# A change to a kernel

A Trainium2 kernel in raw Bass. Each change is traced through the code before it is run; then its result is given, and at the end why.

## The inputs

From the reference program:

~~~python
kernel_name = 'mk_seq_postln_d1_jaxref_r8_f4a712'
_drawn_inputs = setup_inputs
def setup_inputs(seed: int=0):
    np.random.seed(seed)
    _w = jnp.asarray
    def _L0_attn_setup():
        import jax, jax.numpy as jnp
        import numpy as np
        B, T, DM = (2, 256, 128)
        DH = 128
        NH = DM // DH
        ROTARY_BASE = 10000.0
        def fractional_rope(x, base):
            dh = x.shape[-1]
            rot, skip = jnp.split(x, 2, axis=-1)
            width = rot.shape[-1]
            half = width // 2
            t = rot.shape[-2]
            positions = jnp.arange(t)[:, None]
            dims = jnp.arange(half)
            ang_freqs = jnp.power(base, -dims / half)[None, :]
            radians = positions * ang_freqs
            cos = jnp.cos(radians).astype(x.dtype)
            sin = jnp.sin(radians).astype(x.dtype)
            even, odd = jnp.split(rot, 2, axis=-1)
            r_even = even * cos - odd * sin
            r_odd = even * sin + odd * cos
            return jnp.concatenate([r_even, r_odd, skip], axis=-1)
        key = jax.random.key(seed)
        ks = jax.random.split(key, 5)
        scale = (1.0 / DM) ** 0.5
        x = jax.random.normal(ks[0], (B, T, DM), dtype=jnp.float32)
        wq = jax.random.normal(ks[1], (NH, DM, DH), dtype=jnp.float32) * scale
        wk = jax.random.normal(ks[2], (NH, DM, DH), dtype=jnp.float32) * scale
        wv = jax.random.normal(ks[3], (NH, DM, DH), dtype=jnp.float32) * scale
        wo = jax.random.normal(ks[4], (NH * DH, DM), dtype=jnp.float32) * (1.0 / (NH * DH)) ** 0.5
        return {'x': x, 'wq': wq, 'wk': wk, 'wv': wv, 'wo': wo}
    _L0_attn_in = _L0_attn_setup()
    def _L0_ffn_setup():
        import jax, jax.numpy as jnp
        import numpy as np
        def _binarize(w):
            alpha = jax.lax.stop_gradient(jnp.mean(jnp.abs(w), axis=1, keepdims=True))
            bw = alpha * jnp.sign(w)
            return w + jax.lax.stop_gradient(bw - w)
        key = jax.random.key(seed)
        k1, k2, k3, k4, k5 = jax.random.split(key, 5)
        D, H = (128, 512)
        x = jax.random.normal(k1, (64, 196, D), dtype=jnp.float32)
        w1 = jax.random.normal(k2, (H, D), dtype=jnp.float32) * 0.02
        b1 = jax.random.normal(k3, (H,), dtype=jnp.float32) * 0.02
        w2 = jax.random.normal(k4, (D, H), dtype=jnp.float32) * 0.02
        b2 = jax.random.normal(k5, (D,), dtype=jnp.float32) * 0.02
        return {'x': x, 'w1': w1, 'b1': b1, 'w2': w2, 'b2': b2}
    _L0_ffn_in = _L0_ffn_setup()
    _d = {'L0_attn_x': _L0_attn_in['x'], 'L0_attn_wq': _L0_attn_in['wq'], 'L0_attn_wk': _L0_attn_in['wk'], 'L0_attn_wv': _L0_attn_in['wv'], 'L0_attn_wo': _L0_attn_in['wo'], 'L0_ffn_w1': _L0_ffn_in['w1'], 'L0_ffn_b1': _L0_ffn_in['b1'], 'L0_ffn_w2': _L0_ffn_in['w2'], 'L0_ffn_b2': _L0_ffn_in['b2']}
    _x0 = _d['L0_attn_x']
    _d['L0_attn_x'] = jax.random.normal(jax.random.fold_in(jax.random.key(seed), 1), (8, 1024, 128), dtype=_x0.dtype)
    del _x0
    return _d
def setup_inputs(seed=0):
    import zlib
    import numpy as np
    out = dict(_drawn_inputs(seed))
    spreads = {}
    factors = {'L0_attn_wq': 6.157, 'L0_attn_wk': 6.087, 'L0_ffn_b1': 8.0, 'L0_ffn_b2': 2.786}
    for name, (base, spread) in spreads.items():
        noise = np.random.default_rng([zlib.crc32(name.encode()), seed]).standard_normal(out[name].shape)
        drawn = base * np.exp(spread * noise) if base else spread * noise
        out[name] = jnp.asarray(drawn.astype(out[name].dtype))
    for name, factor in factors.items():
        out[name] = (out[name] * factor).astype(out[name].dtype)
    return out
~~~

## The kernel

This version passes the check below.

~~~python
import numpy as np
import concourse.bass as bass
from concourse import mybir
from contextlib import ExitStack
F32 = mybir.dt.float32
F32R = mybir.dt.float32r
BF16 = mybir.dt.bfloat16
ALU = mybir.AluOpType
ACT = mybir.ActivationFunctionType
AX = mybir.AxisListType
LN_EPS = 1e-5
MASKED = -1e30
def attention_ffn_kernel(nc, x, wq, wk, wv, wo, w1, b1, w2, b2, cos_t, sin_t, out):
    B, T, D = x.shape
    H = w1.shape[0]
    P = 128
    NT = T // P
    NF = H // P
    BANK = 512
    TG = BANK // P
    NG = NT // TG
    ROT = D // 2
    BLK = 32
    NB = P // BLK
    QK = 2 * D
    GROUPS = (range(0, 4), range(4, NT))
    SPOT = {r: (g, r * (r + 1) // 2 - rows[0] * (rows[0] + 1) // 2) for g, rows in enumerate(GROUPS) for r in rows}
    SQUARES = [sum(r + 1 for r in rows) for rows in GROUPS]
    GROUP_IN = 16 * NB * NB
    LN_STEPS = 8
    LN2_STEPS = 9
    ctx = ExitStack()
    with ctx:
        def sb(name, shape, dt=F32):
            return ctx.enter_context(nc.sbuf_tensor(name, shape, dt))
        def sem(name):
            return ctx.enter_context(nc.semaphore(name))
        ident = sb("ident", [P, P])
        ident_bf = sb("ident_bf", [P, P], BF16)
        mask_bf = sb("mask_bf", [P, P], BF16)
        minus_half = sb("minus_half", [P, NT])
        cos_sb = sb("cos_sb", [P, NT, 2, ROT])
        sin_sb = sb("sin_sb", [P, NT, 2, ROT])
        w_hi = sb("w_hi", [P, QK], F32R)
        w_lo = sb("w_lo", [P, QK], F32R)
        wvo = sb("wvo", [P, D])
        sgn1T = sb("sgn1T", [P, NF, P], F32R)
        sgn2T = sb("sgn2T", [P, NF, D], F32R)
        sum1 = sb("sum1", [P, NF])
        sum2 = sb("sum2", [P, 1])
        alpha1 = sb("alpha1", [P, NF])
        alpha2 = sb("alpha2", [P, 1])
        b1_sb = sb("b1_sb", [P, NF])
        b2_sb = sb("b2_sb", [P, 1])
        xq = sb("xq", [P, T])
        xT = sb("xT", [P, T])
        xT_hi = sb("xT_hi", [P, T], F32R)
        xT_lo = sb("xT_lo", [P, T], F32R)
        rot_cos = sb("rot_cos", [P, NG, TG, 2, ROT])
        rot_sin = sb("rot_sin", [P, NG, TG, 2, ROT])
        tok = sb("tok", [P, NT, QK])
        qkT_hi = sb("qkT_hi", [P, 2, T], F32R)
        qkT_lo = sb("qkT_lo", [P, 2, T], F32R)
        xa = [sb(f"xa{i}", [P, NT, D]) for i in range(2)]
        negmax = sb("negmax", [P, NT])
        rowsum = sb("rowsum", [P, NT])
        rinv = sb("rinv", [P, NT])
        prob = [sb(f"prob{i}", [P, n * P]) for i, n in enumerate((7, 8, 6))]
        turned = [sb(f"turned{g}", [P, NB, n, BLK]) for g, n in enumerate(SQUARES)]
        probT = [sb(f"probT{g}", [P, NB, n, BLK]) for g, n in enumerate(SQUARES)]
        pxT = sb("pxT", [P, NT, P])
        res1 = sb("res1", [P, NT, D])
        stat1 = sb("stat1", [P, NT, 6])
        ln1 = sb("ln1", [P, LN_STEPS, NT])
        x1 = [sb(f"x1_{i}", [P, NT, D]) for i in range(2)]
        x1T_hi = sb("x1T_hi", [P, T], F32R)
        x1T_lo = sb("x1T_lo", [P, T], F32R)
        hid = sb("hid", [P, NF, T])
        hid_hi = sb("hid_hi", [P, NF, T], F32R)
        hid_lo = sb("hid_lo", [P, NF, T], F32R)
        yT = sb("yT", [P, T])
        res2 = [sb(f"res2_{i}", [P, NT, D]) for i in range(2)]
        stat2 = sb("stat2", [P, NT, 6])
        ln2 = sb("ln2", [P, LN_STEPS, NT])
        neg1 = hid[:, 0, 0:H].rearrange("p (f d) -> p f d", d=D)
        neg2 = hid[:, 0, H:2 * H]
        sgn1 = hid[:, 1, 0:H].rearrange("p (f d) -> p f d", d=D)
        sgn2 = hid[:, 1, H:2 * H]
        w1_sb = hid[:, 2, 0:H].rearrange("p (f d) -> p f d", d=D)
        wv_sb, wvT, wo_sb = (hid[:, 2, H + i * D:H + (i + 1) * D] for i in range(3))
        w2_sb = hid[:, 3, 0:H]
        w_raw = hid[:, 3, H:H + 2 * D]
        pairs = [ctx.enter_context(nc.psum_tensor(f"pair{i}", [P, 2 * BANK], F32)) for i in range(3)]
        banks = [ctx.enter_context(nc.psum_tensor(f"bank{i}", [P, BANK], F32)) for i in range(2)]
        pair_of, bank_of = {}, {}
        s_wvo_in, s_wqk_in, s_table_in, s_ffn_in = sem("s_wvo_in"), sem("s_wqk_in"), sem("s_table_in"), sem("s_ffn_in")
        s_xq_in = sem("s_xq_in")
        s_xa_in, s_stored = ([sem(f"{n}{i}") for i in range(2)] for n in ("s_xa_in", "s_stored"))
        s_probT_in = [sem(f"s_probT_in{g}") for g in range(len(GROUPS))]
        s_const, s_prep, s_prep_pe, s_sums = sem("s_const"), sem("s_prep"), sem("s_prep_pe"), sem("s_sums")
        s_wqk, s_wvo, s_weights = sem("s_wqk"), sem("s_wvo"), sem("s_weights")
        def sems(name, n):
            return [sem(f"{name}{i}") for i in range(n)]
        s_qk, s_qkT, s_score, s_px, s_attn = (
            sems("s_qk", NG), sems("s_qkT", 4), sems("s_score", NT), sems("s_px", NT), sems("s_attn", NG))
        s_x1T, s_up, s_down, s_yTok = sems("s_x1T", NG), sems("s_up", NF), sems("s_down", NG), sems("s_yTok", NG)
        s_xT_hi, s_tok, s_qkT_hi, s_exp, s_pxT = (
            sems("s_xT_hi", NG), sems("s_tok", NG), sems("s_qkT_hi", 4), sems("s_exp", NT), sems("s_pxT", NG))
        s_x1T_hi, s_gelu, s_hid_hi, s_yT = sems("s_x1T_hi", NG), sems("s_gelu", NF), sems("s_hid_hi", NF), sems("s_yT", NG)
        s_xT, s_rot_mul, s_qkT_lo, s_max, s_turned = (
            sems("s_xT", NG), sems("s_rot_mul", NG), sems("s_qkT_lo", 4), sems("s_max", NT), sems("s_turned", NT))
        s_rinv, s_res1, s_stat1, s_x1, s_x1T_lo = (
            sems("s_rinv", NG), sems("s_res1", NT), sems("s_stat1", NG), sems("s_x1", NG), sems("s_x1T_lo", NG))
        s_res2, s_stat2, s_y = sems("s_res2", NG), sem("s_stat2"), sem("s_y")
        s_xT_lo, s_rot_add, s_hid_lo, s_ln1, s_ln2 = (
            sems("s_xT_lo", NG), sems("s_rot_add", NG), sems("s_hid_lo", NF), sems("s_ln1", NG), sem("s_ln2"))
        def half(h):
            return slice(h * BANK, (h + 1) * BANK)
        def tiles(h):
            return range(TG * h, TG * (h + 1))
        def live(c):
            return 0 <= c < B
        block = ctx.enter_context(nc.Block())
        @block.sync
        def _(sp):
            def stripe(c, n):
                return (xq[n * BLK:(n + 1) * BLK, :].rearrange("j (m i) -> j m i", i=BLK),
                        x[c].rearrange("(m j) d -> j m d", j=BLK)[:, :, n * BLK:(n + 1) * BLK])
            sp.dma_start(w_raw[:, 0:D], wq[0]).then_inc(s_wqk_in, 16)
            sp.dma_start(w_raw[:, D:2 * D], wk[0]).then_inc(s_wqk_in, 16)
            for n in (0, 1):
                sp.dma_start(*stripe(0, n)).then_inc(s_xq_in, 16)
            sp.dma_start(wv_sb, wv[0]).then_inc(s_wvo_in, 16)
            sp.dma_start(wo_sb, wo).then_inc(s_wvo_in, 16)
            sp.dma_start(cos_sb[:, :, :, :], cos_t).then_inc(s_table_in, 16)
            sp.dma_start(sin_sb[:, :, :, :], sin_t).then_inc(s_table_in, 16)
            sp.dma_start(w1_sb, w1.rearrange("(p f) d -> p f d", f=NF)).then_inc(s_ffn_in, 16)
            sp.dma_start(w2_sb, w2).then_inc(s_ffn_in, 16)
            sp.dma_start(b1_sb[:, :], b1.rearrange("(p f) -> p f", f=NF)).then_inc(s_ffn_in, 16)
            sp.dma_start(b2_sb[:, :], b2.rearrange("(p a) -> p a", a=1)).then_inc(s_ffn_in, 16)
            def stripes(c):
                sp.wait_ge(s_xT[0], c)
                sp.wait_ge(s_xT[1], c)
                for n in range(NB):
                    sp.dma_start(*stripe(c, n)).then_inc(s_xq_in, 16)
            def tokens(c):
                if c > 1:
                    sp.wait_ge(s_res1[NT - 1], c - 1)
                sp.dma_start(xa[c % 2][:, :, :], x[c].rearrange("(n p) d -> p n d", p=P)).then_inc(s_xa_in[c % 2], 16)
            def carry(g, c):
                sp.wait_ge(s_turned[GROUPS[g][-1]], c + 1)
                if c > 0:
                    sp.wait_ge(s_px[GROUPS[g][-1]], c)
                for n in range(NB):
                    for k in range(NB):
                        sp.dma_start(probT[g][k * BLK:(k + 1) * BLK, n, :, :],
                                     turned[g][n * BLK:(n + 1) * BLK, k, :, :]).then_inc(s_probT_in[g], 16)
            def store(c):
                sp.wait_ge(s_y, c + 1)
                sp.dma_start(out[c].rearrange("(n p) d -> p n d", p=P), res2[c % 2][:, :, :]).then_inc(s_stored[c % 2], 16)
            def step(b):
                if live(b - 3):
                    tokens(b - 3)
                    carry(0, b - 3)
                if 0 < b < B:
                    stripes(b)
                if live(b - 8):
                    store(b - 8)
                if live(b - 3):
                    carry(1, b - 3)
            for b in range(B + 8):
                step(b)
            sp.wait_ge(s_stored[0], 16 * (B // 2))
            sp.wait_ge(s_stored[1], 16 * (B // 2))
        @block.gpsimd
        def _(pool):
            pool.memset(ident[:, :], 0.0).then_inc(s_const, 1)
            pool.memset(ident_bf[:, :], 0.0).then_inc(s_const, 1)
            pool.memset(mask_bf[:, :], 0.0).then_inc(s_const, 1)
            pool.memset(minus_half[:, :], -0.5).then_inc(s_const, 1)
            pool.wait_ge(s_const, 4)
            for m in (ident, ident_bf):
                pool.affine_select(out=m[:, :], in_=m[:, :], compare_op=ALU.not_equal, fill=1.0,
                                   base=0, pattern=[[-1, P]], channel_multiplier=1).then_inc(s_const, 1)
            pool.affine_select(out=mask_bf[:, :], in_=mask_bf[:, :], compare_op=ALU.is_ge, fill=MASKED,
                               base=0, pattern=[[-1, P]], channel_multiplier=1).then_inc(s_const, 1)
            def norm_factors(stat, ln, ts, done, before, sign):
                def after(n):
                    pool.wait_ge(done, before + n)
                mean_e, m2_e, mean_o, m2_o = (stat[:, ts, j] for j in (1, 2, 4, 5))
                total, diff, mean, semi, m2, part, square, rstd = (ln[:, j, ts] for j in range(8))
                pool.tensor_tensor(total, mean_e, mean_o, ALU.add).then_inc(done, 1)
                pool.tensor_tensor(diff, mean_e, mean_o, ALU.subtract).then_inc(done, 1)
                pool.tensor_tensor(m2, m2_e, m2_o, ALU.add).then_inc(done, 1)
                after(2)
                pool.tensor_scalar(ln[:, 2:4, ts], ln[:, 0:2, ts], 0.5 * sign, None, ALU.mult).then_inc(done, 1)
                after(3)
                pool.tensor_scalar(part, m2, 1.0 / D, LN_EPS, ALU.mult, ALU.add).then_inc(done, 1)
                after(4)
                pool.tensor_tensor(square, semi, semi, ALU.mult).then_inc(done, 1)
                after(6)
                pool.tensor_tensor(part, part, square, ALU.add).then_inc(done, 1)
                after(7)
                pool.tensor_tensor(rstd, part, minus_half[:, ts], ALU.pow).then_inc(done, 1)
            def xT_low(h, c):
                pool.wait_ge(s_xT_hi[h], c + 1)
                if c > 0:
                    pool.wait_ge(s_qk[h], c)
                pool.tensor_tensor(xT_lo[:, half(h)], xT[:, half(h)], xT_hi[:, half(h)].bitcast(F32),
                                   ALU.subtract).then_inc(s_xT_lo[h], 1)
            def rotation_sum(h, c):
                pool.wait_ge(s_tok[h], c + 1)
                four = tok[:, TG * h:TG * (h + 1), :].rearrange("p n (j d) -> p n j d", d=D)
                pool.tensor_tensor(four[:, :, :, 0:ROT], rot_cos[:, h, :, :, :], rot_sin[:, h, :, :, :],
                                   ALU.add).then_inc(s_rot_add[h], 1)
            def first_factors(h, c):
                pool.wait_ge(s_stat1[h], c + 1)
                norm_factors(stat1, ln1, slice(TG * h, TG * (h + 1)), s_ln1[h], LN_STEPS * c, 1.0)
            def second_factors(c):
                pool.wait_ge(s_stat2, c + 1)
                if c > 0:
                    pool.wait_ge(s_y, c)
                norm_factors(stat2, ln2, slice(0, NT), s_ln2, LN2_STEPS * c, -1.0)
                pool.wait_ge(s_ln2, LN2_STEPS * c + LN_STEPS)
                pool.tensor_tensor(ln2[:, 6, :], ln2[:, 2, :], ln2[:, 7, :], ALU.mult).then_inc(s_ln2, 1)
            def hidden_low(j, c):
                pool.wait_ge(s_hid_hi[j], c + 1)
                if c > 0:
                    pool.wait_ge(s_down[NG - 1], c)
                pool.tensor_tensor(hid_lo[:, j, :], hid[:, j, :], hid_hi[:, j, :].bitcast(F32),
                                   ALU.subtract).then_inc(s_hid_lo[j], 1)
            def step(b):
                if live(b - 4):
                    first_factors(0, b - 4)
                if live(b - 2):
                    rotation_sum(1, b - 2)
                if live(b - 7):
                    second_factors(b - 7)
                if live(b - 1):
                    xT_low(1, b - 1)
                if live(b - 4):
                    first_factors(1, b - 4)
                if live(b - 5):
                    hidden_low(0, b - 5)
                    hidden_low(1, b - 5)
                if live(b - 1):
                    rotation_sum(0, b - 1)
                if live(b):
                    xT_low(0, b)
                if live(b - 5):
                    hidden_low(2, b - 5)
                    hidden_low(3, b - 5)
            for b in range(B + 7):
                step(b)
        @block.tensor
        def _(pe):
            pe.wait_ge(s_const, 7)
            def setup_turn_wv():
                pe.wait_ge(s_wvo_in, 32)
                pe.transpose(banks[1][:, 0:P], wv_sb, ident[:, :]).then_inc(s_prep_pe, 1)
            def setup_wvo():
                pe.wait_ge(s_prep, 1)
                pe.matmul(banks[1][:, P:P + D], wvT, wo_sb, start=True, stop=True).then_inc(s_prep_pe, 1)
            def wait_freed(task, i, c):
                if task == "score":
                    pe.wait_ge(s_exp[i], c + 1)
                if task == "qk":
                    pe.wait_ge(s_tok[i], c + 1)
                if task == "up":
                    pe.wait_ge(s_gelu[i], c + 1)
                if task == "px":
                    pe.wait_ge(s_pxT[i], c + 1)
                if task == "attn":
                    pe.wait_ge(s_res1[TG * i + TG - 1], c + 1)
                if task == "down":
                    pe.wait_ge(s_yT[i], c + 1)
                if task == "qkT":
                    pe.wait_ge(s_qkT_lo[i], c + 1)
                if task == "x1T":
                    pe.wait_ge(s_x1T_lo[i], c + 1)
                if task == "sgn":
                    pe.wait_ge(s_weights, 1)
                if task == "yTok":
                    pe.wait_ge(s_res2[i], c + 1)
            def next_pair(*task):
                pair_of[task] = pairs[len(pair_of) % len(pairs)]
                if len(pair_of) > len(pairs):
                    wait_freed(*list(pair_of)[-1 - len(pairs)])
                return pair_of[task]
            def next_bank(*task):
                bank_of[task] = banks[len(bank_of) % len(banks)]
                if len(bank_of) > len(banks):
                    wait_freed(*list(bank_of)[-1 - len(banks)])
                return bank_of[task]
            def setup_turn_sgn1():
                pe.wait_ge(s_prep, 3)
                dst = next_bank("sgn", 0, 0)
                for f in range(NF):
                    ins = pe.transpose(dst[:, f * P:(f + 1) * P], sgn1[:, f, :], ident[:, :])
                ins.then_inc(s_prep_pe, 1)
            def setup_turn_sgn2():
                pe.wait_ge(s_prep, 4)
                dst = next_bank("sgn", 1, 0)
                blocks = sgn2.rearrange("d (p f) -> d f p", f=NF)
                for f in range(NF):
                    ins = pe.transpose(dst[:, f * P:(f + 1) * P], blocks[:, f, :], ident[:, :])
                ins.then_inc(s_prep_pe, 1)
            def scores(r, c):
                for n in (0, 1) if r < TG else (2, 3):
                    pe.wait_ge(s_qkT_lo[n], c + 1)
                dst = next_pair("score", r, c)
                me = slice(r * P, (r + 1) * P)
                parts = [(qkT_hi, qkT_hi), (qkT_hi, qkT_lo), (qkT_lo, qkT_hi)]
                for lo in range(0, (r + 1) * P, BANK):
                    hi = min(lo + BANK, (r + 1) * P)
                    diagonal = hi == (r + 1) * P
                    for n, (qp, kp) in enumerate(parts):
                        ins = pe.matmul(dst[:, lo:hi], qp[:, 0, me], kp[:, 1, lo:hi],
                                        start=n == 0, stop=n == 2 and not diagonal)
                    if diagonal:
                        ins = pe.matmul(dst[:, hi - P:hi], ident_bf[:, :], mask_bf[:, :], start=False, stop=True)
                ins.then_inc(s_score[r], 1)
            def weigh(r, c):
                g, spot = SPOT[r]
                if r == 0:
                    pe.wait_ge(s_xa_in[c % 2], 16 * (c // 2 + 1))
                if r == GROUPS[g][0]:
                    pe.wait_ge(s_probT_in[g], GROUP_IN * (c + 1))
                if r % TG == 0:
                    next_bank("px", r // TG, c)
                me = slice((r % TG) * P, (r % TG + 1) * P)
                for j in range(r + 1):
                    ins = pe.matmul(bank_of["px", r // TG, c][:, me], xa[c % 2][:, j, :], probT[g][:, :, spot + j, :],
                                    start=j == 0, stop=j == r)
                ins.then_inc(s_px[r], 1)
            def project_out(h, c):
                if c == 0 and h == 0:
                    pe.wait_ge(s_prep, 2)
                pe.wait_ge(s_pxT[h], c + 1)
                dst = next_bank("attn", h, c)
                for t in range(TG):
                    ins = pe.matmul(dst[:, t * D:(t + 1) * D], pxT[:, TG * h + t, :], wvo[:, :], start=True, stop=True)
                ins.then_inc(s_attn[h], 1)
            def turn_x1(h, c):
                pe.wait_ge(s_x1[h], c + 1)
                dst = next_bank("x1T", h, c)
                for t in range(TG):
                    ins = pe.transpose(dst[:, t * P:(t + 1) * P], x1[c % 2][:, TG * h + t, :], ident[:, :])
                ins.then_inc(s_x1T[h], 1)
            def up(j, c):
                if c == 0 and j == 0:
                    pe.wait_ge(s_weights, 1)
                if j == 0:
                    pe.wait_ge(s_x1T_lo[0], c + 1)
                    pe.wait_ge(s_x1T_lo[1], c + 1)
                dst = next_pair("up", j, c)
                for h in range(NG):
                    pe.matmul(dst[:, half(h)], sgn1T[:, j, :], x1T_hi[:, half(h)], start=True, stop=False)
                    ins = pe.matmul(dst[:, half(h)], sgn1T[:, j, :], x1T_lo[:, half(h)], start=False, stop=True)
                ins.then_inc(s_up[j], 1)
            def project(h, c):
                pe.wait_ge(s_xT_lo[h], c + 1)
                if c == 0 and h == 0:
                    pe.wait_ge(s_wqk, 2)
                dst = next_pair("qk", h, c)
                for n in range(TG):
                    me = slice((TG * h + n) * P, (TG * h + n + 1) * P)
                    cols = slice(n * QK, (n + 1) * QK)
                    pe.matmul(dst[:, cols], xT_hi[:, me], w_hi[:, :], start=True, stop=False)
                    pe.matmul(dst[:, cols], xT_hi[:, me], w_lo[:, :], start=False, stop=False)
                    ins = pe.matmul(dst[:, cols], xT_lo[:, me], w_hi[:, :], start=False, stop=True)
                ins.then_inc(s_qk[h], 1)
            def turn_qk(n, c):
                pe.wait_ge(s_rot_add[n // 2], c + 1)
                dst = next_bank("qkT", n, c)
                for t in range(TG):
                    ins = pe.transpose(dst[:, t * P:(t + 1) * P],
                                       tok[:, TG * (n // 2) + t, (n % 2) * D:(n % 2 + 1) * D], ident[:, :])
                ins.then_inc(s_qkT[n], 1)
            def down(h, c):
                dst = next_bank("down", h, c)
                for j in range(NF):
                    pe.wait_ge(s_hid_lo[j], c + 1)
                    pe.matmul(dst[:, :], sgn2T[:, j, :], hid_hi[:, j, half(h)], start=j == 0, stop=False)
                    ins = pe.matmul(dst[:, :], sgn2T[:, j, :], hid_lo[:, j, half(h)], start=False, stop=j == NF - 1)
                ins.then_inc(s_down[h], 1)
            def turn_y(h, c):
                pe.wait_ge(s_yT[h], c + 1)
                dst = next_bank("yTok", h, c)
                for t in range(TG):
                    me = slice((TG * h + t) * P, (TG * h + t + 1) * P)
                    ins = pe.transpose(dst[:, t * P:(t + 1) * P], yT[:, me], ident[:, :])
                ins.then_inc(s_yTok[h], 1)
            setup_turn_wv()
            setup_wvo()
            def step(b):
                if live(b - 1):
                    turn_qk(0, b - 1)
                if live(b - 3):
                    weigh(4, b - 3)
                    weigh(5, b - 3)
                    weigh(6, b - 3)
                    weigh(7, b - 3)
                if live(b - 1):
                    turn_qk(1, b - 1)
                if live(b - 4):
                    up(0, b - 4)
                    up(1, b - 4)
                if live(b - 3):
                    project_out(1, b - 3)
                if live(b - 5):
                    down(0, b - 5)
                if live(b - 1):
                    turn_qk(2, b - 1)
                    scores(0, b - 1)
                    scores(1, b - 1)
                    scores(2, b - 1)
                if live(b - 5):
                    down(1, b - 5)
                if live(b - 1):
                    turn_qk(3, b - 1)
                if live(b - 4):
                    up(2, b - 4)
                if live(b):
                    project(0, b)
                if live(b - 5):
                    turn_y(0, b - 5)
                if live(b - 4):
                    up(3, b - 4)
                if live(b - 2):
                    weigh(0, b - 2)
                if b - 1 == 0:
                    setup_turn_sgn1()
                if live(b - 2):
                    weigh(1, b - 2)
                    weigh(2, b - 2)
                if live(b - 5):
                    turn_y(1, b - 5)
                if live(b - 1):
                    scores(3, b - 1)
                if live(b - 2):
                    weigh(3, b - 2)
                if live(b - 1):
                    scores(4, b - 1)
                if live(b - 2):
                    project_out(0, b - 2)
                if b - 1 == 0:
                    setup_turn_sgn2()
                if live(b - 1):
                    scores(5, b - 1)
                if live(b - 3):
                    turn_x1(0, b - 3)
                if live(b - 1):
                    scores(6, b - 1)
                    scores(7, b - 1)
                if live(b - 3):
                    turn_x1(1, b - 3)
                if live(b):
                    project(1, b)
            for b in range(B + 5):
                step(b)
        @block.scalar
        def _(act):
            for n in (2, 3):
                act.dma_start(xq[n * BLK:(n + 1) * BLK, :].rearrange("j (m i) -> j m i", i=BLK),
                              x[0].rearrange("(m j) d -> j m d", j=BLK)[:, :, n * BLK:(n + 1) * BLK]
                              ).then_inc(s_xq_in, 16)
            def exponentials(r, c):
                act.wait_ge(s_max[r], c + 1)
                if c > 0 and r % TG == 0:
                    act.wait_ge(s_rinv[r // TG], c)
                if r >= 3:
                    act.wait_ge(s_turned[r - 3], c + 1)
                elif c > 0:
                    act.wait_ge(s_turned[(6, 7, 5)[r]], c)
                act.activation(prob[r % 3][:, 0:(r + 1) * P], pair_of["score", r, c][:, 0:(r + 1) * P], ACT.Exp,
                               bias=negmax[:, r:r + 1], accum_out=rowsum[:, r:r + 1]).then_inc(s_exp[r], 1)
            def xT_high(h, c):
                act.wait_ge(s_xT[h], c + 1)
                if c > 0:
                    act.wait_ge(s_qk[h], c)
                act.activation(xT_hi[:, half(h)], xT[:, half(h)], ACT.Copy).then_inc(s_xT_hi[h], 1)
            def tok_copy(h, c):
                act.wait_ge(s_rot_mul[h], c + 1)
                if c > 0:
                    act.wait_ge(s_qkT[2 * h + 1], c)
                act.activation(tok[:, TG * h:TG * (h + 1), :].rearrange("p n c -> p (n c)"), pair_of["qk", h, c][:, :],
                               ACT.Copy).then_inc(s_tok[h], 1)
            def pxT_copy(h, c):
                act.wait_ge(s_px[TG * h + TG - 1], c + 1)
                if c > 0:
                    act.wait_ge(s_attn[h], c)
                act.activation(pxT[:, TG * h:TG * (h + 1), :].rearrange("p n c -> p (n c)"), bank_of["px", h, c][:, :],
                               ACT.Copy).then_inc(s_pxT[h], 1)
            def qkT_high(n, c):
                act.wait_ge(s_qkT[n], c + 1)
                if c > 0 and n == 0:
                    act.wait_ge(s_score[NT - 1], c)
                act.activation(qkT_hi[:, n % 2, half(n // 2)], bank_of["qkT", n, c][:, :], ACT.Copy).then_inc(s_qkT_hi[n], 1)
            def x1T_high(h, c):
                act.wait_ge(s_x1T[h], c + 1)
                act.activation(x1T_hi[:, half(h)], bank_of["x1T", h, c][:, :], ACT.Copy).then_inc(s_x1T_hi[h], 1)
            def gelu(j, c):
                act.wait_ge(s_up[j], c + 1)
                if c > 0:
                    act.wait_ge(s_hid_lo[j], c)
                act.activation(hid[:, j, :], pair_of["up", j, c][:, :], ACT.Gelu, bias=b1_sb[:, j:j + 1],
                               scale=alpha1[:, j:j + 1]).then_inc(s_gelu[j], 1)
            def hidden_high(j, c):
                act.wait_ge(s_gelu[j], c + 1)
                if c > 0:
                    act.wait_ge(s_down[NG - 1], c)
                act.activation(hid_hi[:, j, :], hid[:, j, :], ACT.Copy).then_inc(s_hid_hi[j], 1)
            def y_half(h, c):
                act.wait_ge(s_down[h], c + 1)
                if c > 0:
                    act.wait_ge(s_yTok[h], c)
                act.activation(yT[:, half(h)], bank_of["down", h, c][:, :], ACT.Identity, bias=b2_sb[:, 0:1],
                               scale=alpha2[:, 0:1]).then_inc(s_yT[h], 1)
            def second_norm(t, c):
                if t == 0:
                    act.wait_ge(s_ln2, LN2_STEPS * (c + 1))
                ins = act.activation(res2[c % 2][:, t, :], res2[c % 2][:, t, :], ACT.Identity, bias=ln2[:, 6, t:t + 1],
                                     scale=ln2[:, 7, t:t + 1])
                if t == NT - 1:
                    ins.then_inc(s_y, 1)
            def step(b):
                if live(b - 3):
                    exponentials(6, b - 3)
                if live(b - 8):
                    second_norm(2, b - 8)
                    second_norm(3, b - 8)
                if live(b - 2):
                    tok_copy(1, b - 2)
                    qkT_high(0, b - 2)
                if live(b - 8):
                    second_norm(4, b - 8)
                if live(b - 3):
                    exponentials(7, b - 3)
                if live(b - 8):
                    second_norm(5, b - 8)
                    second_norm(6, b - 8)
                if live(b - 4):
                    pxT_copy(1, b - 4)
                if live(b - 2):
                    qkT_high(1, b - 2)
                if live(b - 1):
                    xT_high(1, b - 1)
                if live(b - 8):
                    second_norm(7, b - 8)
                if live(b - 5):
                    gelu(0, b - 5)
                    gelu(1, b - 5)
                if live(b - 6):
                    y_half(0, b - 6)
                if live(b - 2):
                    qkT_high(2, b - 2)
                    exponentials(0, b - 2)
                    exponentials(1, b - 2)
                if live(b - 7):
                    second_norm(0, b - 7)
                if live(b - 6):
                    y_half(1, b - 6)
                if live(b - 2):
                    qkT_high(3, b - 2)
                    exponentials(2, b - 2)
                if live(b - 5):
                    hidden_high(0, b - 5)
                    gelu(2, b - 5)
                if live(b - 1):
                    tok_copy(0, b - 1)
                if live(b - 5):
                    gelu(3, b - 5)
                if live(b - 3):
                    pxT_copy(0, b - 3)
                if live(b - 2):
                    exponentials(3, b - 2)
                if live(b - 5):
                    hidden_high(1, b - 5)
                if live(b - 2):
                    exponentials(4, b - 2)
                if live(b - 4):
                    x1T_high(0, b - 4)
                if live(b - 7):
                    second_norm(1, b - 7)
                if live(b - 2):
                    exponentials(5, b - 2)
                if live(b - 5):
                    hidden_high(2, b - 5)
                if live(b - 4):
                    x1T_high(1, b - 4)
                if live(b):
                    xT_high(0, b)
                if live(b - 5):
                    hidden_high(3, b - 5)
            for b in range(B + 8):
                step(b)
        @block.vector
        def _(dve):
            def setup_wvT():
                dve.wait_ge(s_prep_pe, 1)
                dve.tensor_copy(wvT, banks[1][:, 0:P]).then_inc(s_prep, 1)
            def setup_wqk():
                q_part = w_raw[:, 0:D]
                dve.wait_ge(s_wqk_in, 32)
                dve.tensor_scalar(q_part, q_part, 1.0 / D, None, ALU.mult).then_inc(s_sums, 1)
                dve.wait_ge(s_sums, 1)
                dve.tensor_copy(w_hi[:, :], w_raw).then_inc(s_wqk, 1)
                dve.wait_ge(s_wqk, 1)
                dve.tensor_tensor(w_lo[:, :], w_raw, w_hi[:, :].bitcast(F32),
                                  ALU.subtract).then_inc(s_wqk, 1)
            def setup_wvo():
                dve.wait_ge(s_prep_pe, 2)
                dve.tensor_copy(wvo[:, :], banks[1][:, P:P + D]).then_inc(s_prep, 1)
            def setup_signs():
                dve.wait_ge(s_ffn_in, 16 * 4)
                dve.tensor_scalar(neg1, w1_sb, 0.0, None, ALU.is_lt).then_inc(s_sums, 1)
                dve.tensor_scalar(neg2, w2_sb, 0.0, None, ALU.is_lt).then_inc(s_sums, 1)
                dve.wait_ge(s_sums, 3)
                dve.scalar_tensor_tensor(sgn1, w1_sb, 0.0, neg1, ALU.is_gt, ALU.subtract).then_inc(s_prep, 1)
                dve.scalar_tensor_tensor(sgn2, w2_sb, 0.0, neg2, ALU.is_gt, ALU.subtract).then_inc(s_prep, 1)
            def setup_magnitudes():
                dve.tensor_reduce(sum1[:, :], w1_sb, axis=AX.X, op=ALU.add,
                                  apply_absolute_value=True).then_inc(s_sums, 1)
                dve.tensor_reduce(sum2[:, :], w2_sb, axis=AX.X, op=ALU.add,
                                  apply_absolute_value=True).then_inc(s_sums, 1)
            def setup_weights():
                dve.wait_ge(s_prep_pe, 3)
                dve.tensor_copy(sgn1T[:, :, :].rearrange("p f m -> p (f m)"), bank_of["sgn", 0, 0][:, :])
                dve.wait_ge(s_sums, 5)
                dve.tensor_scalar(alpha1[:, :], sum1[:, :], 1.0 / D, None, ALU.mult)
                dve.tensor_scalar(alpha2[:, :], sum2[:, :], 1.0 / H, None, ALU.mult)
                dve.wait_ge(s_prep_pe, 4)
                dve.tensor_copy(sgn2T[:, :, :].rearrange("p f m -> p (f m)"), bank_of["sgn", 1, 0][:, :]).then_inc(s_weights, 1)
            def row_max(r, c):
                dve.wait_ge(s_score[r], c + 1)
                dve.tensor_reduce(negmax[:, r:r + 1], pair_of["score", r, c][:, 0:(r + 1) * P], axis=AX.X, op=ALU.max,
                                  negate=True).then_inc(s_max[r], 1)
            def turn_row(r, c):
                dve.wait_ge(s_exp[r], c + 1)
                for g in range(len(GROUPS)):
                    if c > 0 and r == GROUPS[g][0]:
                        dve.wait_ge(s_probT_in[g], GROUP_IN * c)
                g, spot = SPOT[r]
                dve.transpose(turned[g][:, :, spot:spot + r + 1, :].rearrange("p k m j -> p m k j"),
                              prob[r % 3][:, 0:(r + 1) * P].rearrange("p (m k j) -> p m k j", k=NB, j=BLK)
                              ).then_inc(s_turned[r], 1)
            def reciprocals(h, c):
                rows = slice(TG * h, TG * (h + 1))
                dve.wait_ge(s_exp[TG * h + TG - 1], c + 1)
                if c > 0:
                    dve.wait_ge(s_res1[TG * h + TG - 1], c)
                dve.reciprocal(rinv[:, rows], rowsum[:, rows]).then_inc(s_rinv[h], 1)
            def residual1(r, c):
                if r % TG == 0:
                    dve.wait_ge(s_rinv[r // TG], c + 1)
                    dve.wait_ge(s_attn[r // TG], c + 1)
                    if c > 0:
                        dve.wait_ge(s_x1[r // TG], c)
                me = slice((r % TG) * D, (r % TG + 1) * D)
                dve.scalar_tensor_tensor(res1[:, r, :], bank_of["attn", r // TG, c][:, me], rinv[:, r:r + 1],
                                         xa[c % 2][:, r, :], ALU.mult, ALU.add).then_inc(s_res1[r], 1)
            def statistics1(r, c):
                dve.wait_ge(s_res1[r], c + 1)
                ins = dve.bn_stats(stat1[:, r, :], res1[:, r, :])
                if r % TG == TG - 1:
                    ins.then_inc(s_stat1[r // TG], 1)
            def first_norm(t, c):
                if t % TG == 0:
                    dve.wait_ge(s_ln1[t // TG], LN_STEPS * (c + 1))
                    if c > 1:
                        dve.wait_ge(s_res2[t // TG], c - 1)
                ins = dve.tensor_scalar(x1[c % 2][:, t, :], res1[:, t, :], ln1[:, 2, t:t + 1], ln1[:, 7, t:t + 1],
                                        ALU.subtract, ALU.mult)
                if t % TG == TG - 1:
                    ins.then_inc(s_x1[t // TG], 1)
            def x1T_low(h, c):
                dve.wait_ge(s_x1T_hi[h], c + 1)
                dve.tensor_tensor(x1T_lo[:, half(h)], bank_of["x1T", h, c][:, :], x1T_hi[:, half(h)].bitcast(F32),
                                  ALU.subtract).then_inc(s_x1T_lo[h], 1)
            def residual2(h, c):
                dve.wait_ge(s_yTok[h], c + 1)
                if h == 0 and c > 1:
                    dve.wait_ge(s_stored[c % 2], 16 * (c // 2))
                dve.tensor_tensor(res2[c % 2][:, TG * h:TG * (h + 1), :],
                                  bank_of["yTok", h, c][:, :].rearrange("p (n d) -> p n d", d=D),
                                  x1[c % 2][:, TG * h:TG * (h + 1), :], ALU.add).then_inc(s_res2[h], 1)
            def statistics2(h, c):
                dve.wait_ge(s_res2[h], c + 1)
                if h == 0 and c > 0:
                    dve.wait_ge(s_ln2, LN2_STEPS * c)
                for t in tiles(h):
                    ins = dve.bn_stats(stat2[:, t, :], res2[c % 2][:, t, :])
                if h == NG - 1:
                    ins.then_inc(s_stat2, 1)
            def x_squares(h, c):
                if h == 0:
                    dve.wait_ge(s_xq_in, 16 * NB * (c + 1))
                if c > 0:
                    dve.wait_ge(s_xT_lo[h], c)
                dve.transpose(xT[:, half(h)], xq[:, half(h)]).then_inc(s_xT[h], 1)
            def rotate(h, c):
                if c == 0 and h == 0:
                    dve.wait_ge(s_table_in, 32)
                dve.wait_ge(s_qk[h], c + 1)
                if c > 0:
                    dve.wait_ge(s_rot_add[h], c)
                rows = slice(TG * h, TG * (h + 1))
                turning = pair_of["qk", h, c][:, :].rearrange("p (n j d) -> p n j d", j=2, d=D)[:, :, :, 0:ROT]
                dve.tensor_tensor(rot_cos[:, h, :, :, :], turning, cos_sb[:, rows, :, :], ALU.mult)
                dve.tensor_tensor(rot_sin[:, h, :, :, 0:BLK], turning[:, :, :, BLK:ROT], sin_sb[:, rows, :, 0:BLK],
                                  ALU.mult)
                dve.tensor_tensor(rot_sin[:, h, :, :, BLK:ROT], turning[:, :, :, 0:BLK], sin_sb[:, rows, :, BLK:ROT],
                                  ALU.mult).then_inc(s_rot_mul[h], 1)
            def qkT_low(n, c):
                dve.wait_ge(s_qkT_hi[n], c + 1)
                dve.tensor_tensor(qkT_lo[:, n % 2, half(n // 2)], bank_of["qkT", n, c][:, :],
                                  qkT_hi[:, n % 2, half(n // 2)].bitcast(F32), ALU.subtract).then_inc(s_qkT_lo[n], 1)
            setup_wqk()
            x_squares(0, 0)
            x_squares(1, 0)
            setup_wvT()
            setup_wvo()
            def step(b):
                if live(b - 2):
                    turn_row(0, b - 2)
                    turn_row(1, b - 2)
                    qkT_low(3, b - 2)
                if live(b - 1):
                    rotate(0, b - 1)
                if live(b - 6):
                    residual2(0, b - 6)
                if 0 < b < B:
                    x_squares(0, b)
                if live(b - 6):
                    statistics2(0, b - 6)
                    residual2(1, b - 6)
                if live(b - 4):
                    first_norm(0, b - 4)
                    first_norm(1, b - 4)
                if live(b - 2):
                    row_max(3, b - 2)
                    turn_row(2, b - 2)
                    row_max(4, b - 2)
                if live(b - 4):
                    first_norm(2, b - 4)
                    first_norm(3, b - 4)
                    first_norm(4, b - 4)
                    first_norm(5, b - 4)
                    first_norm(6, b - 4)
                    first_norm(7, b - 4)
                if live(b - 2):
                    row_max(5, b - 2)
                if live(b - 3):
                    residual1(0, b - 3)
                    residual1(1, b - 3)
                    residual1(2, b - 3)
                    residual1(3, b - 3)
                if live(b - 4):
                    x1T_low(0, b - 4)
                if live(b - 2):
                    turn_row(3, b - 2)
                    row_max(6, b - 2)
                if live(b - 4):
                    x1T_low(1, b - 4)
                if live(b - 2):
                    reciprocals(0, b - 2)
                if b - 2 == 0:
                    setup_weights()
                if live(b - 2):
                    turn_row(4, b - 2)
                if live(b - 1):
                    rotate(1, b - 1)
                if live(b - 2):
                    row_max(7, b - 2)
                if 0 < b < B:
                    x_squares(1, b)
                if live(b - 3):
                    statistics1(0, b - 3)
                if b - 1 == 0:
                    setup_magnitudes()
                if live(b - 3):
                    statistics1(1, b - 3)
                    statistics1(2, b - 3)
                    statistics1(3, b - 3)
                if live(b - 1):
                    qkT_low(0, b - 1)
                if live(b - 6):
                    statistics2(1, b - 6)
                if live(b - 2):
                    turn_row(5, b - 2)
                    turn_row(6, b - 2)
                if live(b - 1):
                    qkT_low(1, b - 1)
                if live(b - 2):
                    turn_row(7, b - 2)
                if live(b - 3):
                    residual1(4, b - 3)
                    residual1(5, b - 3)
                    residual1(6, b - 3)
                if b == 0:
                    setup_signs()
                if live(b - 3):
                    residual1(7, b - 3)
                if live(b - 1):
                    row_max(0, b - 1)
                if live(b - 3):
                    statistics1(4, b - 3)
                if live(b - 1):
                    qkT_low(2, b - 1)
                if live(b - 2):
                    reciprocals(1, b - 2)
                if live(b - 1):
                    row_max(1, b - 1)
                if live(b - 3):
                    statistics1(5, b - 3)
                if live(b - 1):
                    row_max(2, b - 1)
                if live(b - 3):
                    statistics1(6, b - 3)
                    statistics1(7, b - 3)
            for b in range(B + 6):
                step(b)
def rotation_tables(T, D, base=10000.0):
    P = 128
    half = D // 4
    freqs = np.power(np.float32(base), -np.arange(half, dtype=np.float32) / np.float32(half), dtype=np.float32)
    radians = np.arange(T, dtype=np.float32)[:, None] * freqs[None, :]
    cos, sin = np.cos(radians), np.sin(radians)
    tables = []
    for halves in ((cos, cos), (-sin, sin)):
        rows = np.concatenate(halves, axis=1).reshape(T // P, P, 1, 2 * half)
        tables.append(np.ascontiguousarray(np.broadcast_to(rows, (T // P, P, 2, 2 * half)).transpose(1, 0, 2, 3)))
    return tables
_INS = ['L0_attn_x', 'L0_attn_wq', 'L0_attn_wk', 'L0_attn_wv', 'L0_attn_wo',
        'L0_ffn_w1', 'L0_ffn_b1', 'L0_ffn_w2', 'L0_ffn_b2']
def kernel(**inputs):
    import concourse.bacc as _bacc
    from concourse.bass_utils import run_bass_kernel_spmd as _run
    nc = _bacc.Bacc("TRN2", target_bir_lowering=False, num_devices=1)
    given = {name: np.ascontiguousarray(inputs[name]) for name in _INS}
    given["cos"], given["sin"] = rotation_tables(given['L0_attn_x'].shape[1], given['L0_attn_x'].shape[2])
    arrays, args = {}, []
    for name, a in given.items():
        arrays[f"in_{name}_dram"] = a
        args.append(nc.dram_tensor(f"in_{name}_dram", a.shape, mybir.dt.from_np(a.dtype), kind="ExternalInput").ap())
    shape = given['L0_attn_x'].shape
    args.append(nc.dram_tensor("out_0_dram", shape, F32, kind="ExternalOutput").ap())
    attention_ffn_kernel(nc, *args)
    r = _run(nc, [arrays], core_ids=[0])
    return r.results[0]["out_0_dram"]
~~~

## The check

Each version is built for the chip and then run in the instruction-level simulator with its race detector on. The run must end, and the outputs must be finite and agree with the reference within bounds. A version can fail by a data race, a semaphore race, a deadlock, NaN or inf, wrong values, a read of memory that it has not written, or a refusal by the build. The simulator fills memory that was never written with NaN and refuses most reads of bytes that still belong to an earlier tile.

## Change 1, to the kernel above

~~~diff
--- before.py
+++ after.py
@@ -504,7 +504,7 @@
                 act.wait_ge(s_up[j], c + 1)
                 if c > 0:
                     act.wait_ge(s_hid_lo[j], c)
-                act.activation(hid[:, j, :], pair_of["up", j, c][:, :], ACT.Gelu, bias=b1_sb[:, j:j + 1],
+                act.activation(pair_of["up", j, c][:, :], pair_of["up", j, c][:, :], ACT.Gelu, bias=b1_sb[:, j:j + 1],
                                scale=alpha1[:, j:j + 1]).then_inc(s_gelu[j], 1)
             def hidden_high(j, c):
                 act.wait_ge(s_gelu[j], c + 1)
~~~

### Trace

1. There is one hunk, in `gelu(j, c)`. The output operand changes from `hid[:, j, :]` (SBUF, [128, 1024] fp32) to `pair_of["up", j, c][:, :]` (PSUM, [128, 1024] fp32, two banks), which is also the input. The wait lines and `s_gelu[j]` stay.

2. Is the new output operand legal? ScalarE may write PSUM with a 4-byte dtype, and `pairs[i]` is F32 with `2 * BANK` = 1024 columns. The input already spans both banks. `b1_sb` and `alpha1` remain [P,1] operands in SBUF. In and out are the same pattern, element for element, so nothing is overwritten ahead of its own read. No refusal appears here.

3. Does the new PSUM write meet another engine's access? The accumulating matmuls of `up(j, c)` end with `ins.then_inc(s_up[j], 1)`, and gelu waits `s_up[j] >= c + 1`. The pair's next owner goes through `next_pair`, which calls `wait_freed("up", j, c)`, that is `pe.wait_ge(s_gelu[i], c + 1)`. That increment is on the activation itself, so it fires at completion of the write as well. For c=0, c=4 and c=7 the same counts 1, 5, 8 apply. The next owner starts each column range with `start=True` (in `scores`, `n == 0`; in `project` and `up`, the first matmul), so the gelu values left there are overwritten. The bank access is ordered.

4. Who writes `hid[:, j, :]` now? The readers are unchanged: `act.activation(hid_hi[:, j, :], hid[:, j, :], ACT.Copy)` and `pool.tensor_tensor(hid_lo[:, j, :], hid[:, j, :], ...)`. The removed output was the only writer of the hidden activations. What remains are the setup aliases:
   - j=0: `neg1` in columns 0:512, `neg2` in 512:1024. All 1024 are written.
   - j=1: `sgn1` in 0:512, `sgn2` in 512:1024. All are written.
   - j=2: `w1_sb` in 0:512; H + i*D for i=0..2 gives 512:640, 640:768, 768:896. Columns 896:1024 have no writer.
   - j=3: `w2_sb` in 0:512, `w_raw` in 512:768. Columns 768:1024 have no writer.

5. Could the stale setup reads be a race before that? For c=0, gelu(0) waits `s_up[0] >= 1`; PE's `up(0, 0)` first waits `s_weights >= 1`. The DVE increment of `s_weights` follows its waits on `s_wqk_in` 32, `s_ffn_in` 64, `s_sums` 5, and `s_prep_pe` 4. PE reached `s_prep_pe` 4 only after `s_prep` 4 and `s_wvo_in` 32. So the neg writes (`s_sums` 3), sgn writes (`s_prep` 3 and 4), wvT (`s_prep` 1) and all the DMA loads are ordered before the activation reads. Pool follows through `s_hid_hi[j]`. No writer of `hid` exists afterwards, so the reads for later c race with nothing.

6. Do the counts still progress? `s_gelu[j]`, `s_hid_hi[j]`, `s_hid_lo[j]` each rise once per c, and `gelu` at c=1 waits `s_hid_lo[j] >= 1`, which Pool gives as before. No wait lost its increment, so there is no hang.

7. Run the first trip. At b=5, c=0, ScalarE issues gelu(0), gelu(1), hidden_high(0), gelu(2), gelu(3), hidden_high(1), hidden_high(2). hidden_high(0) and (1) copy finite masks and signs, which are already wrong data. hidden_high(2) reads `hid[:, 2, 896:1024]`, whose bytes were never written and hold the simulator's NaN fill. `hid_hi[:, 2, 896:1024]` becomes NaN.

8. Does the NaN reach an output? `down(1, 0)` multiplies `sgn2T[:, 2, :]` by `hid_hi[:, 2, 512:1024]`; columns 896:1024 give NaN sums, which `y_half`, `turn_y`, `residual2` and the second norm carry to `out[0]`, tokens 896 to 1023. With j=3 the NaN widens to tokens 768 to 1023. The same content is read for c=7, so every sequence is hit. No branch or mask stops it.

9. Weighing: the in-place PSUM write is legal and ordered; the fault is the missing producer of `hid`. Finite wrong values appear earlier in j=0 and j=1, but those are only judged at the end, while NaN arises on every schedule at hidden_high(2, 0). The root is a read of unwritten SBUF, which under the stated simulator behaviour shows as NaN rather than as a refusal of an earlier tile's bytes. The forecast is NaN on the way and in the outputs, with the unwritten-read verdict as the near alternative.

Verdict before the run: it produces NaN or inf (chance of passing: 1 in 100).

### Result

The version read memory that it had not written, or went out of bounds.

~~~text
RuntimeError: Attempt to read data for sbuf tensor hid (id: 52) accessed memory that's partially uninitialized
~~~

## Trying a fix

Steps 4 and 7 found it: the message's `hid` (id 52) is "partially uninitialized" because `gelu` no longer fills it. Pool cannot read PSUM, so `hid` needs a ScalarE copy that waits for the in-place result; releasing the pair and `hidden_high` must await that copy.

~~~diff
--- before.py
+++ after.py
@@ -268,5 +268,5 @@
                     pe.wait_ge(s_tok[i], c + 1)
                 if task == "up":
-                    pe.wait_ge(s_gelu[i], c + 1)
+                    pe.wait_ge(s_gelu[i], 2 * (c + 1))
                 if task == "px":
                     pe.wait_ge(s_pxT[i], c + 1)
@@ -507,6 +507,8 @@
                 act.activation(pair_of["up", j, c][:, :], pair_of["up", j, c][:, :], ACT.Gelu, bias=b1_sb[:, j:j + 1],
                                scale=alpha1[:, j:j + 1]).then_inc(s_gelu[j], 1)
+                act.wait_ge(s_gelu[j], 2 * c + 1)
+                act.activation(hid[:, j, :], pair_of["up", j, c][:, :], ACT.Copy).then_inc(s_gelu[j], 1)
             def hidden_high(j, c):
-                act.wait_ge(s_gelu[j], c + 1)
+                act.wait_ge(s_gelu[j], 2 * (c + 1))
                 if c > 0:
                     act.wait_ge(s_down[NG - 1], c)
~~~

The copy writes all 1024 columns of `hid[:, j, :]` before either reader, after `s_hid_lo[j]` has released the previous contents. `s_gelu[j]` now rises twice per sequence, and its three waits use 2c + 1 or 2c + 2. The pair stays held until the copy ends, and no new wait depends on another engine. No tensor is added. The remaining risk is a simulator rule about in-place PSUM activation, which seems small. Chance of passing: 94 in 100.

The patched version passed the check.

The run confirms that giving `hid` its writer back removes the refused read, and that the in-place GELU passes with its output kept in PSUM; it was not run on a chip. This cures the fault. Each pair now stays held until a second ScalarE instruction has completed, and both readers still take the values from `hid`. The try's words that `hid` "needs a ScalarE copy" are too strict: Pool cannot read PSUM, but VectorE can, so a VectorE copy with the matching waits could also fill `hid`. No other place needs mending.

## Why change 1 failed

The deciding rule, that a read of unwritten SBUF bytes by an `ACT.Copy` like that of `hidden_high` is refused, comes from the stated check and the message. Before the change, `gelu` filled all 1024 columns of `hid[:, j, :]` before `s_gelu[j]` rose; `hidden_high` waited for that count and Pool for `s_hid_hi[j]`. A chip would be harmed too (not run): GELU results never reach `hid_hi`, so `down` would use masks, signs, weights and leftover bytes.

The trace in hindsight. The real cause was reached, but the predicted symptom was not the one reported. Step 4 decided it: the lost writer and the gaps 896:1024 and 768:1024 recount correctly.

Step 7 is false in "`hid_hi[:, 2, 896:1024]` becomes NaN": the simulator stopped at a read of `hid`. Step 9 is false in "NaN arises on every schedule at hidden_high(2, 0)" and in "shows as NaN": the read of unwritten bytes was itself refused, though not as an earlier tile's bytes. Its forecast of NaN in the outputs falls with that. Step 8's path to `out[0]` was therefore not run.

The failing run by itself left open the in-place PSUM write of steps 2 and 3 for the later sequences. The patched version keeps that write and passed, which bears out that it is accepted and ordered, with the pair's release now at the later count.

To carry over. When a change redirects an instruction's output, list every reader of the old buffer and which bytes of it still have a writer, counting setup aliases column by column. Bytes that only such an alias has written are read without a refusal, but they hold the wrong values. Under this checker a read of SBUF bytes without a writer by an `ACT.Copy` like that of `hidden_high` stops at the read, before any NaN can reach an output.
